# A change to a kernel

A Trainium2 kernel in raw Bass. Each change is traced through the code before it is run; then its result is given, and at the end why.

## The inputs

From the reference program:

~~~python
kernel_name = 'mk_hybrid_d1_jaxref_r4_aa5c6a'
~~~

The reference program's inputs, by name, type and shape:

~~~text
L0_attn_a_x: float32 [4, 1024, 256]
L0_attn_a_M_init: float32 [256, 256]
L0_attn_a_eta_w: float32 [256]
L0_attn_a_eta_b: float32 [1]
L0_attn_a_alpha_w: float32 [256]
L0_attn_a_alpha_b: float32 [1]
L0_attn_a_gate_w: float32 [256]
L0_attn_a_gate_b: float32 [1]
L0_attn_a_vg_w1: float32 [256, 256]
L0_attn_a_vg_w2: float32 [256, 256]
L0_attn_b_Wqkv: float32 [768, 256]
L0_attn_b_bqkv: float32 [768]
L0_attn_b_Wo: float32 [256, 256]
L0_attn_b_bo: float32 [256]
L0_ffn_gate_w: float32 [8, 256]
L0_ffn_w_gate: float32 [8, 256, 352]
L0_ffn_w_up: float32 [8, 256, 352]
L0_ffn_w_down: float32 [8, 352, 256]
L0_ffn_sw_gate: float32 [256, 352]
L0_ffn_sw_up: float32 [256, 352]
L0_ffn_sw_down: float32 [352, 256]
L0_ffn_shared_gate_w: float32 [1, 256]
~~~

## The kernel

This version passes the check below. Parts that the changes do not touch are left out, as marked.

~~~python
import concourse.bass as bass
from concourse import mybir
from contextlib import ExitStack
F32 = mybir.dt.float32
I32 = mybir.dt.int32
U32 = mybir.dt.uint32
BF16 = mybir.dt.bfloat16
ALU = mybir.AluOpType
ACT = mybir.ActivationFunctionType
AX = mybir.AxisListType
P = 128
B, S, D = 4, 1024, 256
TOKENS = B * S
NT = TOKENS // P
KD = D // P
E, TOPK, I = 8, 2, 352
SHARED = E
IP = -(-I // P) * P
KI = IP // P
NBT = (TOKENS * TOPK) // P + E
NB = NBT - 1
SLOTS_ALL = NBT * P
# ... lines 23 to 30 stand in the diff
    sems.append(nc.alloc_semaphore(name))
    return sems[-1]
def release(nc, sems):
    nc.clear_and_free_semaphores(sems)
    nc.all_engine_barrier()
def ffn_phase(nc, tag, X, stats, ident, ones, work, W, weights_loaded, xn_d, ys, store=None):
    ctx = ExitStack()
    sems = []
    ctx.callback(release, nc, sems)
    with ctx:
        sb = lambda n, s, d=F32: ctx.enter_context(nc.sbuf_tensor(f"{tag}_{n}", s, d))
        sem = lambda n: new_semaphore(nc, sems, f"{tag}_{n}")
# ... lines 43 to 45 left out
        row = lambda: work[:, next(rows), :]
        src = [row() for u in range(SRC)]
        srcT = [row().rearrange("p (k t) -> p k t", k=KD) for u in range(2)]
        silu = [sb(f"silu{u}", [P, I]) for u in range(2)]
        hid = [sb(f"hid{u}", [P, IP]) for u in range(2)]
        hidT = [sb(f"hidT{u}", [P, KI, P]) for u in range(2)]
        yb = [row() for u in range(2)]
        mv = sb("mv", [P, NT, 2])
# ... lines 54 to 59 stand in the diff
        one256 = sb("one256", [P, NT * E])
        choices = lambda: row().rearrange("p (t e) -> p t e", e=E)
        eq = choices()
# ... lines 63 to 66 left out
        gap = sb("gap", [P, NT])
        cw = [sb(f"cw{k}", [P, NT]) for k in range(TOPK)]
        sg = sb("sg", [P, NT])
# ... lines 70 to 79 left out
        CH = TOPK * NT
# ... lines 81 to 91 left out
        slots_i = sb("slots_i", [P, NBT, 2], I32)
        ble = sb("ble", [1, NBT, E])
        bex = sb("bex", [1, NBT])
# ... lines 95 to 109 stand in the diff
        T_done = sem("T_done"); srcT_ready = sem("srcT_ready")
        g_done = sem("g_done"); u_done = sem("u_done"); silu_done = sem("silu_done")
        hid_ready = sem("hid_ready"); hT_done = sem("hT_done"); hidT_ready = sem("hidT_ready")
        d_done = sem("d_done"); d_used = sem("d_used")
        y_ready = sem("y_ready")
        y_sent = [sem(f"y_sent{u}") for u in range(SRC)]
# ... lines 116 to 119 left out
        UNROLL = {"shared": 2, "routed": SRC, "late": 2}
        runs = []
        n = 0
        while n < NS:
            k, width = kind(n), UNROLL[kind(n)]
# ... lines 125 to 129 left out
            n += max(times * width, 1)
        tile = lambda n, k: n if k == "shared" else n - NB
        buffer = lambda n0, u, k: (n0 - NA + u) % SRC if k == "routed" else (n0 + u) % 2
# ... lines 133 to 149 stand in the diff
                sp.dma_start(got[:, t, :, :], results[t]).then_inc(got_loaded[t], 16)
            with sp.Fori(1, NT // GS) as tt:
                for s in range(GS):
                    sp.wait_ge(got_used, tt * GS + (s - GS + 1))
                    sp.dma_start(got[:, s, :, :], results[tt * GS + s]).then_inc(got_loaded[s], 16)
# ... lines 155 to 157 left out
        def _(pool):
# ... lines 159 to 165 left out
            nc.gpsimd.affine_select(out=upper[:, :], in_=upper[:, :], compare_op=ALU.is_gt, fill=0.0,
                                    base=0, pattern=[[1, P]], channel_multiplier=-1).then_inc(consts_done, 1)
# ... lines 168 to 171 left out
            nc.gpsimd.iota(dump[:, :], [[P, NBT]], base=ROWS_ALL + P, channel_multiplier=1,
                           allow_small_or_imprecise_dtypes=True).then_inc(consts_done, 1)
            def fetch(j):
                u = j % SRC
                if j >= SRC:
                    pool.wait_ge(y_sent[u], j // SRC * 16)
# ... lines 178 to 182 left out
            def send(j):
                pool.wait_ge(y_ready, j + 1)
                pool.sem_inc(due, 1)
                nc.gpsimd.indirect_dma_start(
# ... lines 187 to 194 stand in the diff
                fetch(j)
            for j in range(NB):
                if j + AHEAD < NB:
                    fetch(j + AHEAD)
                send(j)
            if store is not None:
                out_pt, stored = store
                for t in range(0, NT, GS):
                    pool.wait_ge(got_used, t + GS)
                    pool.dma_start(out_pt[:, t:t + GS, :], X[:, t:t + GS, :]).then_inc(stored, 16)
        @block.scalar
        def _(act):
# ... lines 207 to 220 stand in the diff
            def silu_step(n, u):
                act.wait_ge(g_done, n + 1)
                nc.scalar.activation(silu[u][:, :], psG[u][:, 0:I], ACT.Silu).then_inc(silu_done, 1)
            def y_out(n, s, sent=None):
                act.wait_ge(d_done, n + 1)
                if sent is not None:
                    act.wait_ge(y_sent[(s - 2) % SRC], sent)
# ... lines 228 to 240 stand in the diff
                    y_out(n - 1, j % SRC, None if j < 2 else i * 16 + ((j - 2) // SRC + 1) * 16)
            source_out(0, 0)
            for n0, times, k in runs:
                if n0 == NA - 2:
# ... lines 245 to 252 left out
        def _(dve):
# ... lines 254 to 260 left out
            nc.vector.reciprocal(rstd[:, :], rstd[:, :])
            dve.drain().then_inc(rstd_ready, 1)
# ... lines 263 to 278 stand in the diff
                at = lg[:, :, 0:E] if k == 0 else lg2[:, :, :]
                nc.vector.tensor_reduce(mx[k][:, :], at, AX.X, ALU.max)
                dve.drain()
                nc.vector.tensor_tensor(eq[:, :, :], at, over_e(mx[k]), ALU.is_equal)
                dve.drain()
                nc.vector.tensor_tensor(eq[:, :, :], eq[:, :, :], index, ALU.mult)
                dve.drain()
                nc.vector.tensor_reduce(ix[:, :], eq[:, :, :], AX.X, ALU.min)
                dve.drain()
                nc.vector.tensor_tensor(pk[k][:, :, :], index, over_e(ix), ALU.is_equal)
                dve.drain()
                if k == 0:
                    nc.vector.scalar_tensor_tensor(lg2[:, :, :], pk[0][:, :, :], -3.0e38, lg[:, :, 0:E],
                                                   ALU.mult, ALU.add)
                    dve.drain().then_inc(chosen, 1)
                else:
                    nc.vector.tensor_tensor(both[:, :, :], pk[0][:, :, :], pk[1][:, :, :], ALU.add)
                    nc.vector.tensor_tensor(gap[:, :], mx[0][:, :], mx[1][:, :], ALU.subtract)
                    dve.drain().then_inc(chosen, 1)
            by_e = lambda ap: ap.rearrange("p (t e) -> p e t", e=E)
            def counts():
                dve.wait_ge(rank_done, 1)
# ... lines 301 to 321 left out
            def positions():
# ... lines 323 to 340 left out
            def one_hots(i):
                c = slice(i * PIECE, (i + 1) * PIECE)
                over = lambda v, n: v[:, c, None].to_broadcast([P, PIECE, n])
                if i >= 2:
                    dve.wait_ge(inv_done, i - 1)
                nc.vector.tensor_tensor(hot_j[:, :, :], iota_j[:, None, :].to_broadcast([P, PIECE, NBT]),
                                        over(pos_j, NBT), ALU.is_equal)
                nc.vector.tensor_tensor(hot_p[i % 2][:, :, :], iota_p[:, None, :].to_broadcast([P, PIECE, P]),
                                        over(pos_p, P), ALU.is_equal)
                dve.drain()
                nc.vector.tensor_tensor(hot_id[i % 2][:, :, 0, :], hot_j[:, :, :], over(tile1, NBT), ALU.mult)
                nc.vector.tensor_scalar(hot_id[i % 2][:, :, 1, :], hot_j[:, :, :], lane[:, :], None, ALU.mult)
                dve.drain().then_inc(inv_ready, 1)
            def slots():
                dve.wait_ge(inv_done, CH // PIECE)
# ... lines 356 to 368 left out
            def block_experts():
# ... lines 370 to 374 left out
                nc.vector.tensor_scalar(bexi[:, :], bex[:, :], float(E - 1), None, ALU.min).then_inc(bex_done, 1)
            def hidden(n, u):
                dve.wait_ge(u_done, n + 1)
                dve.wait_ge(silu_done, n + 1)
                nc.vector.tensor_tensor(hid[u][:, 0:I], silu[u][:, :], psU[u][:, 0:I], ALU.mult).then_inc(hid_ready, 1)
# ... lines 380 to 382 left out
            def add_shared(n, u, t):
                dve.wait_ge(d_done, n + 1)
                nc.vector.scalar_tensor_tensor(X[:, t, :], psD[:, 0:D], sg[:, bass.ds(t, 1)], X[:, t, :],
                                               ALU.mult, ALU.add).then_inc(d_used, 1)
            def source(n, u, t, sent):
                if sent:
# ... lines 389 to 394 stand in the diff
                    for i in range(2):
                        if k == 0:
                            dve.wait_ge(got_loaded[s + i], count)
                        last = nc.vector.scalar_tensor_tensor(X[:, t + i, :], got[:, s + i, k, :],
# ... lines 399 to 403 left out
                if store is None:
                    for i in range(2):
                        nc.vector.bn_stats(stats[:, t + i, :], X[:, t + i, :])
            def step(n, n0, u, k, between=None):
# ... lines 408 to 436 stand in the diff
            with dve.Fori(EARLY // GS, NT // GS) as tt:
                for s in range(0, GS, 2):
                    combine(tt * GS + s, s, tt * 16 + 16)
        @block.tensor
        def _(pe):
            def transpose_rows(bank, u):
# ... lines 443 to 470 stand in the diff
                nc.tensor.matmul(psR[0], upper[:, :], flat, start=True, stop=True)
                nc.tensor.matmul(psR[1], ones[:, :], flat, start=True, stop=True).then_inc(rank_done, 1)
            def inverse(i):
                pe.wait_ge(inv_ready, i + 1)
                for c in range(PIECE):
                    last = nc.tensor.matmul(psI, hot_p[i % 2][:, c, :], hot_id[i % 2][:, c, :, :].rearrange("p a j -> p (a j)"),
                                            start=(i == 0 and c == 0), stop=(i == CH // PIECE - 1 and c == PIECE - 1))
                last.then_inc(inv_done, 1)
            def rows_in(n, b, k, loaded):
                if k == "routed":
                    pe.wait_ge(src_loaded[b], loaded)
                else:
# ... lines 483 to 501 stand in the diff
                    pe.wait_ge(hidT_ready, n)
                for k in range(KI):
                    last = nc.tensor.transpose(psH[:, k * P:(k + 1) * P], hid[u][:, k * P:(k + 1) * P], ident[:, :])
                last.then_inc(hT_done, 1)
            def down(n, u, e, before):
# ... lines 507 to 509 left out
                elif before == "routed":
                    pe.wait_ge(y_ready, n - NA)
# ... lines 512 to 517 left out
            def expert(n, k):
                if k != "routed":
                    return SHARED
                return pe.value_load(bexi[0:1, bass.ds(n - NA, 1)], min_val=0, max_val=E - 1)
            def step(n, n0, u, k, i=0, known=None, more=False):
                here = n0 + u
# ... lines 524 to 529 stand in the diff
                    loaded = None
                    if nk == "routed":
# ... lines 532 to 548 stand in the diff
                if n0 == NA:
                    pe.wait_ge(bex_done, 1)
                if times:
                    with pe.Fori(0, times) as i:
# ... lines 553 to 562 left out
NC = S // CHUNK
HALVES = P // CHUNK
# ... lines 565 to 567 left out
def memory_phase(nc, tag, X, x_loaded, stats, ident, ones, work, m0T, w1T, w2T, weights_loaded, rates_w, rates_b, gate_w, gate_b, later_loads):
    ctx = ExitStack()
    sems = []
    ctx.callback(release, nc, sems)
    with ctx:
        sb = lambda n, s, d=F32: ctx.enter_context(nc.sbuf_tensor(f"{tag}_{n}", s, d))
        sem = lambda n: new_semaphore(nc, sems, f"{tag}_{n}")
# ... lines 575 to 590 left out
        half = sb("half", [P, HALVES])
# ... lines 592 to 599 left out
        gate = sb("gate", [P, NC, B]); dec = sb("dec", [P, NC, B]); cdec = sb("cdec", [P, NC, B])
        beta = sb("beta", [P, NC, B]); boc = sb("boc", [P, NC, B]); rc = sb("rc", [P, NC, B])
        c2 = sb("c2", [P, NC, B]); coef = sb("coef", [P, NC, 2, B]); kk = sb("kk", [P, NC, B])
        A = [sb(f"A{v}", [P, B]) for v in range(2)]; n2 = sb("n2", [P, B]); n2c = sb("n2c", [P, B]); cA = sb("cA", [P, B])
# ... lines 604 to 609 left out
        ps = [ctx.enter_context(nc.psum_tensor(f"{tag}_ps{i}", [P, 512], F32)) for i in range(8)]
        psO = [ps[0:2], ps[2:4]]; psU = ps[4:6]; psE = ps[6]; psF = ps[7]
        psT, psM, psG, psK = ps[0:2], ps[2], ps[5:7], ps[7]
        keys = lambda k: km[:, k, 0:ROWS]
        TB = NT // B
# ... lines 615 to 657 left out
        def _(act):
            nc.scalar.preload_act_table(ACT.Sqrt)
            def scales(b):
                tiles = slice(b * TB, (b + 1) * TB)
# ... lines 662 to 695 left out
            def step(tq, v, first=False):
                t = tq * 4 + v
                q, c = v // 2, v % 2
                if not first:
                    act.wait_ge(f_done, tq * 8 + (-4 if q == 0 else 0))
                for o in range(KD):
                    act.wait_ge(o_done, t * KD + (o + 1))
                    nc.scalar.copy(y[q][:, o, :, c, :], psO[c][o][:, 0:B * XC].rearrange("p (b x) -> p b x", b=B)[:, :, 0:CHUNK]
                                   ).then_inc(y_copied, 1)
                for j in range(KD):
                    act.wait_ge(us_ready, t * KD + (j + 1))
                    nc.scalar.activation(h[q][:, j, :, c, :], h[q][:, j, :, c, :], ACT.Silu).then_inc(h_ready, 1)
                act.wait_ge(ER_done, t + 1)
                nc.scalar.copy(Erow[0:ROWS, :], psE[0:ROWS, D:2 * D]).then_inc(Erow_ready, 1)
# ... lines 710 to 715 left out
        def _(dve):
# ... lines 717 to 719 left out
            def scales(b):
                tiles = slice(b * TB, (b + 1) * TB)
# ... lines 722 to 743 left out
            def normalise(t, u):
                nc.vector.tensor_scalar(xn[u][:, :], X[:, t, :], mv[:, t, 0:1], rstd[:, bass.ds(t, 1)],
                                        ALU.subtract, ALU.mult).then_inc(n_ready, 1)
# ... lines 747 to 821 left out
            def step(tq, v, no_result, first=False):
                t = tq * 4 + v
                q, c = v // 2, v % 2
                scale = A[v % 2]
# ... lines 826 to 900 left out
        def _(pe):
# ... lines 902 to 967 left out
            def step(tq, v, no_result, first=False, last_step=False):
                t = tq * 4 + v
                q, c = v // 2, v % 2
                if not first:
                    pe.wait_ge(Erow_ready, t)
                for o in range(KD):
                    nc.tensor.matmul(psO[v % 2][o][:, 0:B * XC], Erow[:, o * P:(o + 1) * P],
                                     G[:, t, :, :].rearrange("p b c -> p (b c)"), start=False, stop=True).then_inc(o_done, 1)
                if not last_step:
                    if not first:
                        pe.wait_ge(ye_ready, t)
                    first_memory(t + 1, v + 1, 0)
                pe.wait_ge(y_copied, t * KD + KD)
                if not first:
                    pe.wait_ge(n2_ready, t)
                for j in range(KD):
                    for o in range(KD):
                        last = nc.tensor.matmul(psU[j][:, 0:B * CHUNK], w1T[:, o, j * P:(j + 1) * P],
                                                y[q][:, o, :, c, :], start=(o == 0), stop=(o == KD - 1))
                    last.then_inc(u_done, 1)
                if not last_step:
                    first_memory(t + 1, v + 1, 1)
                if not no_result:
                    result_hidden(tq, v, 0)
                    result_outputs(tq, v, 0)
                pe.wait_ge(hs_ready, t * KD + KD)
                for o in range(KD):
                    for j in range(KD):
                        last = nc.tensor.matmul(psE[:, o * B:(o + 1) * B], w2s[:, j, o * P:(o + 1) * P], hs[:, j, :],
                                                start=(j == 0), stop=(j == KD - 1))
                last.then_inc(e_done, 1)
                if not no_result:
                    result_hidden(tq, v, 1)
                pe.wait_ge(ET_ready, t + 1)
                for o in range(KD):
                    last = nc.tensor.matmul(psE[0:ROWS, D + o * P:D + (o + 1) * P], ET[:, o, :, :].rearrange("p t b -> p (t b)"),
                                            ident[:, :], start=True, stop=True)
                last.then_inc(ER_done, 1)
                pe.wait_ge(prods_ready, t + 1)
                nc.tensor.matmul(psU[1][:, 256:256 + 2 * B], ones[:, :], prods[:, :, :].rearrange("p q b -> p (q b)"),
                                 start=True, stop=True).then_inc(pq_done, 1)
                if not no_result:
                    result_outputs(tq, v, 1)
# ... lines 1011 to 1023 left out
HEADS, HD = 16, 16
GROUP = 4
NG = HEADS // GROUP
CT = 4
CW = CT * P
NCH = TOKENS // CW
QT = S // P
# ... lines 1031 to 1037 left out
SLOTS = 2 * QT
# ... lines 1039 to 1080 left out
        last = nc.tensor.matmul(out[j:j + 32, :], stationary[:, j:j + 32], moving, start=True, stop=True,
                                tile_position=(0, j), skip_group_check=True)
# ... lines 1083 to 1107 left out
        last = nc.tensor.matmul(bank[0:GROUP * 3, q * P:(q + 1) * P],
                                a.mx3[:, v * (QT // 2) + q, :, :].rearrange("p r c -> p (r c)"),
                                identb[:, :], start=True, stop=True)
# ... lines 1111 to 1119 left out
    ctx = ExitStack()
# ... lines 1121 to 1123 left out
        sb = lambda n, s, d=F32: ctx.enter_context(nc.sbuf_tensor(f"{tag}_{n}", s, d))
        sem = lambda n: new_semaphore(nc, sems, f"{tag}_{n}")
# ... lines 1126 to 1128 left out
def qkv_phase(nc, tag, X, stats, ident, identb, wqk, wv, bqk, bv, bo, weights_loaded, a, qk_d, v_d):
    ctx = ExitStack()
    sems = []
    ctx.callback(release, nc, sems)
    with ctx:
        sb = lambda n, s, d=F32: ctx.enter_context(nc.sbuf_tensor(f"{tag}_{n}", s, d))
        sem = lambda n: new_semaphore(nc, sems, f"{tag}_{n}")
# ... lines 1136 to 1138 left out
        NM = 2 * KD
# ... lines 1140 to 1142 left out
        ps = [ctx.enter_context(nc.psum_tensor(f"{tag}_ps{i}", [P, 512], F32)) for i in range(6)]
        psT, psQ, psV = ps[0:2], ps[2:4], ps[4:6]
# ... lines 1145 to 1152 left out
        BESIDE, MAX_AT = 3, NM + CT
# ... lines 1154 to 1160 left out
        def _(sp):
            for c in range(NCH):
                u = c % 2
                b, half = divmod(c, NCH // B)
# ... lines 1165 to 1321 left out
    first = (s + LEAD) % SLOTS * SHARE
# ... lines 1323 to 1329 left out
def units_before(b, g, s):
    uses = lambda g, s: len(taken_along(b, g, s)[2]) + (s in SUMS_T)
    here = sum(uses(gg, x) for gg in range(g) for x in range(SLOTS)) + sum(uses(g, x) for x in range(s))
# ... lines 1333 to 1340 left out
def scores_phase(nc, tag, ident, identb, a, qk_d, v_d, O):
    ctx = ExitStack()
    sems = []
    ctx.callback(release, nc, sems)
    with ctx:
        sb = lambda n, s, d=F32: ctx.enter_context(nc.sbuf_tensor(f"{tag}_{n}", s, d))
        sem = lambda n: new_semaphore(nc, sems, f"{tag}_{n}")
# ... lines 1348 to 1382 left out
        def _(act):
            nc.scalar.preload_act_table(ACT.Exp)
            def exps(b, g, s, r, first=False):
# ... lines 1386 to 1389 left out
                nc.scalar.activation(pt[s % 2][:, r, :], psE[use % E_BANKS][:, :], ACT.Exp,
                                     scale=HD ** -0.5).then_inc(p_ready, 1)
# ... lines 1392 to 1414 left out
        def _(dve):
            nc.vector.memset(psO[:, :], 0.0).then_inc(psO_cleared, 1)
            def divide(b, g, h, use, bank):
# ... lines 1418 to 1421 left out
                tiles = bass.ds(b * QT + h * (QT // 2), QT // 2)
# ... lines 1423 to 1426 left out
            def slots(b, g, which, first=False):
                for s in which:
                    use, bank = units_before(b, g, s)
                    nb, ng, which_max = taken_along(b, g, s)
                    for v in which_max:
                        dve.wait_ge(s_done, use + 1)
                        maximum_reduction(nc, a, psS[bank], ng, v).then_inc(s_used, 1)
                        use, bank = use + 1, 1 - bank
# ... lines 1435 to 1447 left out
            use, bank = units_before(B - 1, NG - 1, SLOTS)
            divide(B - 1, NG - 1, 1, use, bank)
        @block.tensor
        def _(pe):
# ... lines 1452 to 1461 left out
            def scores(b, g, s, r, first=False):
                half, kt = divmod(s, QT)
                bank = bank_of_exps(b, g, exps_of(b, g).index((s, r)), first)
                by_columns(nc, bank[:, :], ks[g][0:MROWS, r, kt * P:(kt + 1) * P],
                           qs[g][0:MROWS, r, half * HALF:(half + 1) * HALF]).then_inc(e_done, 1)
            def sums(b, g, s, part, first=False):
                half, kt = divmod(s, QT)
# ... lines 1469 to 1480 left out
            def unit(b, g, s, ng, v, use, bank, first=False):
                if not (first and use < 2):
                    pe.wait_ge(s_used, use - 1)
                maximum_products(nc, a, psS[bank], ng, v).then_inc(s_done, 1)
# ... lines 1485 to 1490 left out
            def slots(b, g, which, first=False, last=False):
                nb, ng = following(b, g)
                pb, pg = (b, g - 1) if g else (b - 1, NG - 1)
                for s in which:
                    use, bank = units_before(b, g, s)
# ... lines 1496 to 1505 left out
                    for part in range(2):
                        scores(b, g, s, 2 * part, first and s == 0)
                        for v in units[part:part + 1]:
                            unit(b, g, s, mg, v, use, bank, first)
                            use, bank = use + 1, 1 - bank
# ... lines 1511 to 1532 left out
            use, bank = units_before(B - 1, NG - 1, SLOTS)
            sums_T(B - 1, NG - 1, 1, use, bank)
def out_projection_phase(nc, tag, X, stats, ident, wo, weights_loaded, O):
    ctx = ExitStack()
    sems = []
    ctx.callback(release, nc, sems)
    with ctx:
        sb = lambda n, s, d=F32: ctx.enter_context(nc.sbuf_tensor(f"{tag}_{n}", s, d))
        sem = lambda n: new_semaphore(nc, sems, f"{tag}_{n}")
        o = [sb(f"o{u}", [P, D]) for u in range(4)]
        oT = [sb(f"oT{u}", [P, KD, P]) for u in range(2)]
        psT = [ctx.enter_context(nc.psum_tensor(f"{tag}_psT{u}", [P, 512], F32)) for u in range(2)]
# ... lines 1545 to 1548 left out
        def _(act):
            def rows_out(t, u):
                act.wait_ge(T_done, t + 1)
                nc.scalar.copy(oT[u % 2][:, :, :].rearrange("p k t -> p (k t)"), psT[u % 2][:, 0:D]).then_inc(oT_ready, 1)
            for u in range(4):
                nc.scalar.copy(o[u][:, :], O[:, u, :]).then_inc(o_copied, 1)
            with act.Fori(0, NT // 4 - 1) as tt:
                for u in range(4):
                    rows_out(tt * 4 + u, u)
                    nc.scalar.copy(o[u][:, :], O[:, tt * 4 + (u + 4), :]).then_inc(o_copied, 1)
# ... lines 1559 to 1561 left out
        def _(dve):
            with dve.Fori(0, NT // 4) as tt:
                for u in range(4):
                    t = tt * 4 + u
                    dve.wait_ge(y_done, t + 1)
                    nc.vector.tensor_tensor(X[:, t, :], X[:, t, :], psY[u % 2][:, 0:D], ALU.add).then_inc(y_used, 1)
# ... lines 1568 to 1570 left out
        def _(pe):
# ... lines 1572 to 1587 left out
            pe.wait_ge(*weights_loaded)
# ... lines 1589 to 1591 left out
            with pe.Fori(0, NT // 4 - 1) as tt:
                for u in range(4):
                    t = tt * 4 + (3 + u)
                    transposes(t + 1, u)
# ... lines 1596 to 1602 stand in the diff
            return where.enter_context(nc.sbuf_tensor(name, shape, dtype))
        X = alloc(ctx, "X", [P, NT, D])
        stats = alloc(ctx, "stats", [P, NT, 6])
# ... lines 1606 to 1612 stand in the diff
        ys = nc.dram_tensor("expert_rows", [ROWS_ALL + SLOTS_ALL, D], F32).ap()
        qk_d = nc.dram_tensor("query_key_parts", [2, 3, B, D, S], BF16).ap()
        v_d = nc.dram_tensor("values", [B, NG, P, QT, GROUP * VC], F32).ap()
        sem = lambda n: ctx.enter_context(nc.semaphore(n))
        x_loaded = [sem(f"x_loaded{q}") for q in range(B)]; memory_loaded = sem("memory_loaded"); moe_loaded = sem("moe_loaded"); experts_loaded = sem("experts_loaded")
        attention_loaded = sem("attention_loaded"); zero_ready = sem("zero_ready")
        ident_ready = sem("ident_ready"); stored = sem("stored"); wo_loaded = sem("wo_loaded")
        def load_down(sp, down, loaded):
            sp.dma_start(down[:, 0:I // P, :, :], down_a).then_inc(loaded, 16)
            sp.dma_start(down[0:I % P, I // P, :, :], down_b).then_inc(loaded, 16)
        first_half = ExitStack()
        with first_half:
            M0 = alloc(first_half, "M0", [P, KD, D])
            W1 = alloc(first_half, "W1", [P, KD, D]); W2 = alloc(first_half, "W2", [P, KD, D])
# ... lines 1627 to 1636 stand in the diff
                    sp.dma_start(dst[:, :, :], src).then_inc(attention_loaded, 16)
                sp.dma_start(Bqk[:, :], bqk).then_inc(attention_loaded, 16)
                sp.dma_start(Bv[:, :], bv.to_broadcast([P, D])).then_inc(attention_loaded, 16)
                sp.dma_start(Bo[:, :], bo.to_broadcast([P, D])).then_inc(attention_loaded, 16)
            with nc.Block() as block:
                @block.sync
                def _(sp):
                    for q, loaded in enumerate(x_loaded):
                        tiles = slice(q * NT // len(x_loaded), (q + 1) * NT // len(x_loaded))
                        sp.dma_start(X[:, tiles, :], x[:, tiles, :]).then_inc(loaded, 16)
                    for dst, src in ((M0, m0T), (W1, w1T), (W2, w2T), (Rw, rates_w)):
                        sp.dma_start(dst[:, :, :], src).then_inc(memory_loaded, 16)
                    sp.dma_start(Rb[ROWS:, :], rates_b).then_inc(memory_loaded, 16)
                    sp.dma_start(Gw[:, :], gate_w).then_inc(memory_loaded, 16)
# ... lines 1651 to 1657 left out
                def _(pool):
                    nc.gpsimd.memset(ident[:, :], 0.0).then_inc(ident_ready, 1)
                    pool.wait_ge(ident_ready, 1)
                    nc.gpsimd.affine_select(out=ident[:, :], in_=ident[:, :], compare_op=ALU.not_equal, fill=1.0,
                                            base=0, pattern=[[-1, P]], channel_multiplier=1).then_inc(ident_ready, 1)
# ... lines 1663 to 1675 stand in the diff
                    nc.vector.memset(W["down"][I % P:P, I // P, :, :], 0.0)
                    dve.drain().then_inc(zero_ready, 1)
# ... lines 1678 to 1684 stand in the diff
            ffn_phase(nc, "moe2", X, stats, ident, ones, work, W, (experts_loaded, 16 * 3), xn_d, ys, (out, stored))
def kernel(**inputs):
    import numpy as np
# ... lines 1688 to 1691 left out
    att = lambda n: a["L0_attn_b_" + n]
    moe = lambda n: a["L0_ffn_" + n]
    tiles = lambda w: w.reshape(-1, P, w.shape[-1]).transpose(1, 0, 2)
# ... lines 1695 to 1701 stand in the diff
        "m0T": tiles(mem("M_init").T), "w1T": tiles(mem("vg_w1").T), "w2T": tiles(mem("vg_w2").T),
# ... lines 1703 to 1712 stand in the diff
        "bv": bqkv[:, 2].reshape(1, D), "bo": att("bo").reshape(1, D),
    }
# ... lines 1715 to 1724 left out
~~~

## The check

Each version is built for the chip and then run in the instruction-level simulator with its race detector on. The run must end, and the outputs must be finite and agree with the reference within bounds. A version can fail by a data race, a semaphore race, a deadlock, NaN or inf, wrong values, a read of memory that it has not written, or a refusal by the build. The simulator fills memory that was never written with NaN and refuses most reads of bytes that still belong to an earlier tile.

## Change 1, to the kernel above

~~~diff
--- before.py
+++ after.py
@@ -23,8 +23,11 @@
 ROWS_ALL = TOPK * TOKENS
 SRC = 6
 AHEAD = 4
-NA = 16
+LOOK = 8
+BESIDE = (TOKENS // P - LOOK) // LOOK
+NA = LOOK + 16
 PIECE = 8
+GU = 2 * I
 NS = NT + NB
 EPS = 1e-5
 def new_semaphore(nc, sems, name):
@@ -54,6 +57,9 @@
         rstd = sb("rstd", [P, NT])
         eps = sb("eps", [P, 1])
         lg = sb("lg", [P, NT, E + 1])
+        EX = NT - LOOK
+        extra_T = [row().rearrange("p (k t) -> p k t", k=KD) for u in range(2)]
+        half_gate = sb("half_gate", [P, NT]); half_gap = sb("half_gap", [P, NT])
         iota8 = sb("iota8", [P, E])
         upper = sb("upper", [P, P])
         iotab = sb("iotab", [1, NBT])
@@ -95,15 +101,15 @@
         bexi = sb("bexi", [1, NBT], I32)
         ps = [ctx.enter_context(nc.psum_tensor(f"{tag}_ps{i}", [P, 512], F32)) for i in range(8)]
         psT, psH, psG, psU, psD = ps[0], ps[1], ps[2:4], ps[4:6], ps[6]
-        psL = ps[2]
+        psL = ps[7]
         psR = (ps[7][:, 0:NT * E], ps[7][:, NT * E:2 * NT * E])
         psI = ps[7][:, 0:2 * NBT]
         consts_done = sem("consts_done"); ones_set = sem("ones_set")
         var_done = sem("var_done"); std_done = sem("std_done"); rstd_ready = sem("rstd_ready")
-        l_src = sem("l_src"); l_T = sem("l_T"); l_srcT = sem("l_srcT"); l_lg = sem("l_lg"); lg_ready = sem("lg_ready")
-        sg_done = sem("sg_done"); chosen = sem("chosen"); rank_done = sem("rank_done"); cw_done = sem("cw_done")
+        x_src = sem("x_src"); x_T = sem("x_T"); x_srcT = sem("x_srcT"); l_lg = sem("l_lg"); lg_ready = sem("lg_ready")
+        sg_done = sem("sg_done"); sg_all = sem("sg_all"); chosen = sem("chosen"); rank_done = sem("rank_done"); cw_done = sem("cw_done")
         bex_done = sem("bex_done"); slots_ready = sem("slots_ready"); inv_ready = sem("inv_ready"); inv_done = sem("inv_done")
-        xn_stored = [sem(f"xn_stored{u}") for u in range(AHEAD)]
+        xn_stored = [sem(f"xn_stored{u}") for u in range(SRC)]
         due = sem("due")
         src_ready = sem("src_ready")
         src_loaded = [sem(f"src_loaded{u}") for u in range(SRC)]
@@ -133,17 +139,19 @@
         sent_by = lambda u: 16 * len(range(u, NB, SRC))
         ROUNDS = NB // SRC
         PEELED = 6 + NB % 2
-        FOUND = 4 + CH // PIECE + 1
+        FOUND = LOOK + 4 + CH // PIECE + 1
         EARLY = min(NT, 2 * (NT - NA - 2)) // GS * GS
         block = ctx.enter_context(nc.Block())
         @block.sync
         def _(sp):
             results = ys[0:ROWS_ALL, :].rearrange("(k t p) d -> t p k d", k=TOPK, p=P)
-            with sp.Fori(0, NT // AHEAD) as tt:
-                for u in range(AHEAD):
-                    sp.wait_ge(l_src, tt * AHEAD + (u + 1))
-                    sp.dma_start(xn_d.rearrange("(t p) d -> t p d", p=P)[tt * AHEAD + u], src[u][:, :]
-                                 ).then_inc(xn_stored[u], 16)
+            kept = xn_d.rearrange("(t p) d -> t p d", p=P)
+            for n in range(LOOK):
+                sp.wait_ge(src_ready, n + 1)
+                sp.dma_start(kept[n], src[n % 2][:, :]).then_inc(xn_stored[n % 2], 16)
+                for x in range(n * BESIDE, (n + 1) * BESIDE):
+                    sp.wait_ge(x_src, x + 1)
+                    sp.dma_start(kept[LOOK + x], src[2 + x % 4][:, :]).then_inc(xn_stored[2 + x % 4], 16)
             for u in range(SRC):
                 sp.wait_ge(y_sent[u], sent_by(u))
             for t in range(GS):
@@ -187,8 +195,8 @@
                     out=ys, out_offset=bass.IndirectOffsetOnAxis(ap=slots_i[:, j, 1:2].bitcast(U32), axis=0),
                     in_=yb[j % 2][:, :], in_offset=None).then_inc(y_sent[j % SRC], 16)
             pool.wait_ge(slots_ready, 1)
-            for u in range(AHEAD):
-                pool.wait_ge(xn_stored[u], 16 * (NT // AHEAD))
+            for u in range(SRC):
+                pool.wait_ge(xn_stored[u], 16 * (LOOK // 2 if u < 2 else EX // 4))
             for j in range(AHEAD):
                 if j < 2:
                     pool.wait_ge(T_done, NA - 1 + j)
@@ -207,14 +215,16 @@
             nc.scalar.preload_act_table(ACT.Sqrt)
             act.wait_ge(var_done, 1)
             nc.scalar.activation(rstd[:, :], mv[:, :, 1], ACT.Sqrt, bias=eps[:, :]).then_inc(std_done, 1)
-            nc.scalar.preload_act_table(ACT.Sigmoid)
-            with act.Fori(0, NT // 2) as tt:
-                for u in range(2):
-                    act.wait_ge(l_T, tt * 2 + (u + 1))
-                    nc.scalar.copy(srcT[u][:, :, :].rearrange("p k t -> p (k t)"), ps[u][:, 0:D]).then_inc(l_srcT, 1)
-            act.wait_ge(lg_ready, 1)
-            nc.scalar.activation(sg[:, :], lg[:, :, E], ACT.Sigmoid).then_inc(sg_done, 1)
             nc.scalar.preload_act_table(ACT.Silu)
+            def extra_out(x):
+                act.wait_ge(x_T, x + 1)
+                nc.scalar.copy(extra_T[x % 2][:, :, :].rearrange("p k t -> p (k t)"), psT[:, 0:D]).then_inc(x_srcT, 1)
+            def logits_out(n, u):
+                nc.scalar.copy(lg[:, n, :], psG[u][:, I:I + E + 1])
+                nc.scalar.activation(half_gate[:, n:n + 1], psG[u][:, I + E:I + E + 1], ACT.Tanh, scale=0.5).then_inc(sg_done, 1)
+            def gates_out():
+                act.wait_ge(lg_ready, 1)
+                nc.scalar.activation(half_gate[:, LOOK:], lg[:, LOOK:, E], ACT.Tanh, scale=0.5).then_inc(sg_all, 1)
             def source_out(n, u):
                 act.wait_ge(T_done, n + 1)
                 nc.scalar.copy(srcT[u][:, :, :].rearrange("p k t -> p (k t)"), psT[:, 0:D]).then_inc(srcT_ready, 1)
@@ -228,13 +238,21 @@
                 nc.scalar.copy(yb[s % 2][:, :], psD[:, 0:D]).then_inc(y_ready, 1)
             def choice_weights():
                 act.wait_ge(chosen, 2)
-                nc.scalar.activation(cw[0][:, :], gap[:, :], ACT.Sigmoid)
-                nc.scalar.activation(cw[1][:, :], gap[:, :], ACT.Sigmoid, scale=-1.0).then_inc(cw_done, 1)
-                nc.scalar.preload_act_table(ACT.Silu)
+                nc.scalar.activation(half_gap[:, :], gap[:, :], ACT.Tanh, scale=0.5).then_inc(cw_done, 1)
             def step(n, n0, u, k, i=0):
+                look = k == "shared" and n < LOOK
+                if look:
+                    extra_out(n * BESIDE)
                 silu_step(n, (n0 + u) % 2)
+                if look:
+                    logits_out(n, n % 2)
+                    extra_out(n * BESIDE + 1)
                 if n0 + u + 1 < NS:
                     source_out(n + 1, (n0 + u + 1) % 2)
+                if look:
+                    extra_out(n * BESIDE + 2)
+                if n0 + u == LOOK + 1:
+                    gates_out()
                 before = n0 + u - 1
                 if NA <= before and (k == "routed" or before < LAST):
                     j = before - NA
@@ -263,16 +281,31 @@
             def normalise(u, t):
                 return nc.vector.tensor_scalar(src[u][:, 0:D], X[:, t, :], mv[:, t, 0:1], rstd[:, bass.ds(t, 1)],
                                                ALU.subtract, ALU.mult)
-            for t in range(AHEAD):
-                normalise(t, t).then_inc(l_src, 1)
-            with dve.Fori(1, NT // AHEAD) as tt:
-                for u in range(AHEAD):
-                    dve.wait_ge(l_T, tt * AHEAD + (u + 1 - AHEAD))
-                    dve.wait_ge(xn_stored[u], tt * 16)
-                    normalise(u, tt * AHEAD + u).then_inc(l_src, 1)
-            dve.wait_ge(l_lg, 1)
-            nc.vector.tensor_copy(lg[:, :, :].rearrange("p t e -> p (t e)"), psL[:, 0:NT * (E + 1)])
-            dve.drain().then_inc(lg_ready, 1)
+            def extra(x):
+                if x >= 4:
+                    dve.wait_ge(x_T, x - 3)
+                    dve.wait_ge(xn_stored[2 + x % 4], x // 4 * 16)
+                normalise(2 + x % 4, LOOK + x).then_inc(x_src, 1)
+            def gate_of(n):
+                dve.wait_ge(sg_done, n + 1)
+                nc.vector.tensor_scalar(sg[:, n:n + 1], half_gate[:, n:n + 1], 0.5, 0.5, ALU.mult, ALU.add)
+                dve.drain()
+            def gates_of_rest():
+                dve.wait_ge(sg_all, 1)
+                nc.vector.tensor_scalar(sg[:, LOOK:], half_gate[:, LOOK:], 0.5, 0.5, ALU.mult, ALU.add)
+                dve.drain()
+            def choose_first():
+                dve.wait_ge(l_lg, 1)
+                dve.wait_ge(consts_done, 2)
+                nc.vector.tensor_copy(lg[:, LOOK:, :].rearrange("p t e -> p (t e)"), psL[:, 0:EX * (E + 1)])
+                dve.drain().then_inc(lg_ready, 1)
+                choose(0)
+                gates_of_rest()
+            def choice_weights():
+                dve.wait_ge(cw_done, 1)
+                nc.vector.tensor_scalar(cw[0][:, :], half_gap[:, :], 0.5, 0.5, ALU.mult, ALU.add)
+                nc.vector.tensor_scalar(cw[1][:, :], half_gap[:, :], -0.5, 0.5, ALU.mult, ALU.add)
+                dve.drain()
             def choose(k):
                 over_e = lambda v: v[:, :, None].to_broadcast([P, NT, E])
                 index = iota8[:, None, :].to_broadcast([P, NT, E])
@@ -389,6 +422,8 @@
                     dve.wait_ge(y_sent[u], sent_by(u))
                 else:
                     dve.wait_ge(T_done, n - 1)
+                if isinstance(n, int) and 2 <= n < LOOK + 2:
+                    dve.wait_ge(xn_stored[u], n // 2 * 16)
                 normalise(u, t).then_inc(src_ready, 1)
             def combine(t, s, count):
                 for k in range(TOPK):
@@ -408,29 +443,35 @@
                 ahead, here = n0 + u + 2, n0 + u
                 if ahead < NS and kind(ahead) != "routed":
                     source(n + 2, here % 2, tile(n + 2, kind(ahead)), LAST <= ahead < LAST + 2)
+                if k == "shared" and n < LOOK:
+                    gate_of(n)
                 hidden_out(n, here % 2)
+                if k == "shared" and n < LOOK:
+                    for x in range(n * BESIDE + 4, min(n * BESIDE + 4 + BESIDE, EX)):
+                        extra(x)
                 if here + 1 < NS:
                     hidden(n + 1, (here + 1) % 2)
                 if between is not None:
                     between()
                 if k != "routed":
                     add_shared(n, here % 2, tile(n, k))
-            for u in range(AHEAD):
-                dve.wait_ge(xn_stored[u], 16 * (NT // AHEAD))
             normalise(0, 0).then_inc(src_ready, 1)
+            extra(0)
             normalise(1, 1).then_inc(src_ready, 1)
-            dve.wait_ge(consts_done, 2)
+            for x in range(1, 4):
+                extra(x)
             hidden(0, 0)
-            finding = {0: lambda: choose(0), 1: lambda: choose(1), 2: counts, 3: positions,
+            finding = {LOOK: choose_first, LOOK + 1: lambda: choose(1), LOOK + 2: counts, LOOK + 3: positions,
                        FOUND - 1: block_experts, FOUND: slots}
             for n in range(NA):
-                step(n, n, 0, "shared", finding.get(n, (lambda: one_hots(n - 4)) if 0 <= n - 4 < CH // PIECE else None))
+                i = n - LOOK - 4
+                step(n, n, 0, "shared", finding.get(n, (lambda: one_hots(i)) if 0 <= i < CH // PIECE else None))
             with dve.Fori(0, (NB - PEELED) // 2) as i:
                 for u in range(2):
                     step(i * 2 + (NA + u), NA, u, "routed")
             for n in range(LAST - PEELED, LAST):
                 step(n, n, 0, "routed")
-            dve.wait_ge(cw_done, 1)
+            choice_weights()
             for n in range(LAST, NS):
                 t = 2 * (n - LAST - 2)
                 step(n, n, 0, "late", (lambda: combine(t, t % GS, 16 * (t // GS + 1))) if 0 <= t < EARLY else None)
@@ -443,28 +484,21 @@
                 for k in range(KD):
                     last = nc.tensor.transpose(bank[:, k * P:(k + 1) * P], src[u][:, k * P:(k + 1) * P], ident[:, :])
                 return last
-            def logits_in(t, b, first=False):
-                pe.wait_ge(l_src, t + 1)
-                if not first:
-                    pe.wait_ge(l_srcT, t - 1)
-                transpose_rows(ps[b % 2], b).then_inc(l_T, 1)
-            def logits(t, u):
-                pe.wait_ge(l_srcT, t + 1)
+            def extra_in(x):
+                pe.wait_ge(x_src, x + 1)
+                n, i = divmod(x, BESIDE)
+                if x:
+                    pe.wait_ge(x_srcT, x)
+                if x == 0 or i == BESIDE - 1:
+                    pe.wait_ge(srcT_ready, 1 if x == 0 else n + 2)
+                transpose_rows(psT, 2 + x % 4).then_inc(x_T, 1)
+            def extra_logits(x):
+                pe.wait_ge(x_srcT, x + 1)
                 for k in range(KD):
-                    nc.tensor.matmul(psL[:, bass.ds(t * (E + 1), E + 1)], srcT[u][:, k, :],
-                                     W["router"][:, k, :], start=(k == 0), stop=(k == KD - 1))
-            pe.wait_ge(weights_loaded[0], weights_loaded[1])
-            logits_in(0, 0, True)
-            logits_in(1, 1, True)
-            with pe.Fori(0, NT // AHEAD - 1) as tt:
-                for u in range(AHEAD):
-                    logits(tt * AHEAD + u, u % 2)
-                    logits_in(tt * AHEAD + (u + 2), (u + 2) % AHEAD)
-            for t in range(NT - AHEAD, NT):
-                logits(t, t % 2)
-                if t + 2 < NT:
-                    logits_in(t + 2, (t + 2) % AHEAD)
-            pe.drain().then_inc(l_lg, 1)
+                    last = nc.tensor.matmul(psL[:, x * (E + 1):(x + 1) * (E + 1)], extra_T[x % 2][:, k, :],
+                                            W["gate_up"][:, k, (E + 1) * GU:], start=(k == 0), stop=(k == KD - 1))
+                if x == EX - 1:
+                    last.then_inc(l_lg, 1)
             def ranks():
                 pe.wait_ge(chosen, 2)
                 flat = both[:, :, :].rearrange("p t e -> p (t e)")
@@ -483,19 +517,29 @@
                     pe.wait_ge(src_ready, tile(n, k) + 1)
                 if not (isinstance(n, int) and n == 0):
                     pe.wait_ge(srcT_ready, n)
+                if isinstance(n, int) and 0 < n <= LOOK:
+                    pe.wait_ge(x_srcT, (n - 1) * BESIDE + 2)
                 transpose_rows(psT, b).then_inc(T_done, 1)
             def gate_up(n, u, e):
                 pe.wait_ge(srcT_ready, n + 1)
-                if isinstance(n, int) and n < 2:
-                    pe.wait_ge(lg_ready, 1)
-                else:
+                if not (isinstance(n, int) and n < 2):
                     pe.wait_ge(hid_ready, n - 1)
+                if isinstance(n, int) and 2 <= n < LOOK + 2:
+                    pe.wait_ge(sg_done, n - 1)
+                shared = isinstance(e, int) and e == SHARED
+                look = isinstance(n, int) and n < LOOK
                 for half, (bank, done) in enumerate(((psG, g_done), (psU, u_done))):
+                    first = I * (1 - half) if shared else I * half
+                    width = I + E + 1 if look and half == 0 else I
                     for k in range(KD):
-                        last = nc.tensor.matmul(bank[u][:, 0:I], srcT[u][:, k, :],
-                                                W["gate_up"][:, k, e, half * I:(half + 1) * I],
+                        last = nc.tensor.matmul(bank[u][:, 0:width], srcT[u][:, k, :],
+                                                W["gate_up"][:, k, bass.ds(e * GU + first, width)],
                                                 start=(k == 0), stop=(k == KD - 1))
                     last.then_inc(done, 1)
+                    if look:
+                        extra_logits(n * BESIDE + half)
+                        if half == 0:
+                            extra_in(n * BESIDE + 1)
             def hidden_T(n, u):
                 pe.wait_ge(hid_ready, n + 1)
                 if not (isinstance(n, int) and n == 0):
@@ -524,6 +568,10 @@
                 here_e, before_e = known if known is not None else (expert(n, k), None)
                 if here:
                     hidden_T(n - 1, (here - 1) % 2)
+                if 0 < here <= LOOK:
+                    extra_logits(n * BESIDE - 1)
+                if here < LOOK:
+                    extra_in(n * BESIDE)
                 gate_up(n, here % 2, here_e)
                 if here + 1 < NS:
                     nk = kind(here + 1)
@@ -532,17 +580,20 @@
                         j = here + 1 - NA
                         loaded = i * 16 + (j // SRC + 1) * 16
                     rows_in(n + 1, buffer(here + 1, 0, nk), nk, loaded)
-                if 6 <= here < 6 + CH // PIECE:
-                    inverse(here - 6)
-                if here == 3:
+                if LOOK + 6 <= here < LOOK + 6 + CH // PIECE:
+                    inverse(here - LOOK - 6)
+                if here == LOOK + 3:
                     ranks()
                 next_e = expert(n + 1, kind(here + 1)) if more else None
                 if here and before_e is None:
                     before_e = expert(n - 1, kind(here - 1))
                 if here:
                     down(n - 1, (here - 1) % 2, before_e, kind(here - 2) if here >= 2 else None)
+                if here < LOOK:
+                    extra_in(n * BESIDE + 2)
                 return next_e, here_e
             rows_in(0, 0, "shared", None)
+            pe.wait_ge(weights_loaded[0], weights_loaded[1])
             known = None
             looped = [n0 for n0, times, k in runs if times]
             for n0, times, k in runs:
@@ -1596,7 +1647,7 @@
                     product(t, (3 + u) % 4)
             product(NT - 1, 3)
 def memory_moe_attention_moe_kernel(nc, x, m0T, w1T, w2T, rates_w, rates_b, gate_w, gate_b,
-                                    gate_up, down_a, down_b, router, wqk, wv, wo, bqk, bv, bo, out):
+                                    gate_up, down_a, down_b, wqk, wv, wo, bqk, bv, bo, out):
     ctx = ExitStack()
     with ctx:
         def alloc(where, name, shape, dtype=F32):
@@ -1606,7 +1657,7 @@
         ident = alloc(ctx, "ident", [P, P]); identb = alloc(ctx, "identb", [P, P], BF16)
         ones = alloc(ctx, "ones", [P, P])
         work = alloc(ctx, "work", [P, NT, D])
-        W = {"router": alloc(ctx, "W_router", [P, KD, E + 1])}
+        W = {}
         Wqk = alloc(ctx, "Wqk", [P, KD, 2 * D]); Wv = alloc(ctx, "Wv", [P, KD, D])
         Bqk = alloc(ctx, "Bqk", [P, 2 * KD]); Bv = alloc(ctx, "Bv", [P, D]); Bo = alloc(ctx, "Bo", [P, D])
         xn_d = nc.dram_tensor("normalised_rows", [TOKENS, D], F32).ap()
@@ -1627,10 +1678,9 @@
             Rw = alloc(first_half, "Rw", [P, KD, 2]); Rb = alloc(first_half, "Rb", [ROWS + 2, 1])
             Gw = alloc(first_half, "Gw", [P, KD]); Gb = alloc(first_half, "Gb", [P, 1])
             W["down"] = alloc(first_half, "W_down1", [P, KI, E + 1, D])
-            W["gate_up"] = alloc(first_half, "W_gate_up1", [P, KD, E + 1, 2 * I])
+            W["gate_up"] = alloc(first_half, "W_gate_up1", [P, KD, (E + 1) * GU + E + 1])
             def later_loads(sp):
-                sp.dma_start(W["router"][:, :, :], router).then_inc(moe_loaded, 16)
-                sp.dma_start(W["gate_up"][:, :, :, :], gate_up).then_inc(moe_loaded, 16)
+                sp.dma_start(W["gate_up"][:, :, :], gate_up).then_inc(moe_loaded, 16)
                 sp.wait_ge(zero_ready, 1)
                 load_down(sp, W["down"], moe_loaded)
                 for dst, src in ((Wqk, wqk), (Wv, wv)):
@@ -1663,13 +1713,13 @@
                     pool.wait_ge(ident_ready, 2)
                     nc.gpsimd.tensor_copy(identb[:, :], ident[:, :])
             memory_phase(nc, "mem", X, x_loaded, stats, ident, ones, work, M0, W1, W2, (memory_loaded, 16 * 7), Rw, Rb, Gw, Gb, later_loads)
-            ffn_phase(nc, "moe1", X, stats, ident, ones, work, W, (moe_loaded, 16 * 4), xn_d, ys)
+            ffn_phase(nc, "moe1", X, stats, ident, ones, work, W, (moe_loaded, 16 * 3), xn_d, ys)
         attention_phase(nc, "att", X, stats, ident, identb, Wqk, Wv, Bqk, Bv, Bo, (attention_loaded, 16 * 5),
                         qk_d, v_d, work)
         second_half = ExitStack()
         with second_half:
             W["down"] = alloc(second_half, "W_down2", [P, KI, E + 1, D])
-            W["gate_up"] = alloc(second_half, "W_gate_up2", [P, KD, E + 1, 2 * I]); Wo = alloc(second_half, "Wo", [P, KD, D])
+            W["gate_up"] = alloc(second_half, "W_gate_up2", [P, KD, (E + 1) * GU + E + 1]); Wo = alloc(second_half, "Wo", [P, KD, D])
             with nc.Block() as block:
                 @block.vector
                 def _(dve):
@@ -1678,7 +1728,7 @@
                 @block.sync
                 def _(sp):
                     sp.dma_start(Wo[:, :, :], wo).then_inc(wo_loaded, 16)
-                    sp.dma_start(W["gate_up"][:, :, :, :], gate_up).then_inc(experts_loaded, 16)
+                    sp.dma_start(W["gate_up"][:, :, :], gate_up).then_inc(experts_loaded, 16)
                     sp.wait_ge(zero_ready, 2)
                     load_down(sp, W["down"], experts_loaded)
             out_projection_phase(nc, "out", X, stats, ident, Wo, (wo_loaded, 16), work)
@@ -1695,7 +1745,9 @@
     wqkv = att("Wqkv").reshape(HEADS, 3, HD, D)
     bqkv = att("bqkv").reshape(HEADS, 3, HD)
     experts = lambda n: np.concatenate([moe("w_" + n), moe("sw_" + n)[None]])
-    gate_up = np.concatenate([experts("gate"), experts("up")], axis=2)
+    routed = np.concatenate([moe("w_gate"), moe("w_up")], axis=2).transpose(1, 0, 2).reshape(D, E * GU)
+    router = np.concatenate([moe("gate_w"), moe("shared_gate_w")]).T
+    gate_up = np.concatenate([routed, moe("sw_up"), moe("sw_gate"), router], axis=1)
     down = experts("down")
     arrays = {
         "x": mem("x").reshape(NT, P, D).transpose(1, 0, 2),
@@ -1703,10 +1755,9 @@
         "rates_w": tiles(np.stack([mem("eta_w"), mem("alpha_w")], 1)),
         "rates_b": np.concatenate([mem("eta_b"), mem("alpha_b")]).reshape(2, 1),
         "gate_w": mem("gate_w").reshape(KD, P).T, "gate_b": mem("gate_b").reshape(1, 1),
-        "gate_up": gate_up.reshape(E + 1, KD, P, 2 * I).transpose(2, 1, 0, 3),
+        "gate_up": tiles(gate_up),
         "down_a": down[:, :I // P * P].reshape(E + 1, I // P, P, D).transpose(2, 1, 0, 3),
         "down_b": down[:, I // P * P:].transpose(1, 0, 2),
-        "router": tiles(np.concatenate([moe("gate_w"), moe("shared_gate_w")]).T),
         "wqk": tiles(wqkv[:, 0:2].transpose(3, 1, 0, 2).reshape(D, 2 * D)),
         "wv": tiles(wqkv[:, 2].transpose(2, 0, 1).reshape(D, D)), "wo": tiles(att("Wo").T),
         "bqk": bqkv[:, 0:2].transpose(1, 0, 2).reshape(2 * KD, P).T,
~~~

### Trace

1. The diff, in order.
 - Constants: `LOOK=8`, `BESIDE=(32-8)/8=3`, `NA=24`, `GU=704`; NB=71, NS=103.
 - Buffers: `extra_T` (two work rows), `half_gate`, `half_gap`; `EX=24`. `psL` moves from bank 2 to bank 7. New semaphores `x_src`, `x_T`, `x_srcT`, `sg_all`; `xn_stored` grows to 6.
 - SP: storing of rows is unrolled. Pool: final counts change.
 - ACT: Sigmoid becomes Tanh, with `extra_out`, `logits_out`, `gates_out`.
 - DVE: `extra`, `gate_of`, `choose_first`, `choice_weights`, shifted `finding`.
 - PE: `extra_in`, `extra_logits`, wide gate matmul, shifted `ranks` and `inverse`.
 - Weights: router is appended to `gate_up`, and load counts become 3.

2. Layout. `gate_up` has 8·704 routed columns, then sw_up, sw_gate, router: 5632+352+352+9=6345, and the tile has `(E+1)*GU+E+1`=6345. For e=8, half 0, first=352: columns 5984..6344 with width 361, i.e. sw_gate and then the router. Half 1 starts at 5632, sw_up. Routed e=7, half 1 ends at 4928+704=5632, in bounds. `extra_logits` reads from 9·704=6336, nine columns, the router. The widest output is 361 fp32, inside one bank. Late steps use SHARED as an int, so they take the swapped order too.

3. Load counts. moe1 receives gate_up, down_a, down_b: 48 = 16·3. moe2 already waited 48 and its loads are the same three. The PE waits for the weights after the first transpose, before any matmul that uses them.

4. Is `psT` overwritten before ACT empties it? PE order: `rows_in(0)`; extra_in(0) waits `srcT_ready` 1; extra_in(1) waits `x_srcT` 1; rows_in(1) waits `x_srcT` (1-1)·3+2=2; extra_in(2) waits `srcT_ready` 2. Middle, n=3: in(9) waits x_srcT 9, in(10) waits 10, rows_in(4) waits 11, in(11) waits srcT_ready 5. Last, n=7: rows_in(8) waits 23, in(23) waits srcT_ready 9. In step 8 extra_logits(23) waits x_srcT 24, ahead of rows_in(9), which has no such wait of its own. Every overwrite follows its read.

5. Is `extra_T[x%2]` rewritten while a matmul reads it? extra_out(x) waits x_T x+1, and the PE issues logits(x-2) before in(x). The Trainium skill (TensorE) states that matmuls complete in program order, so the increment from in(x) covers that reader.

6. `src` slots and stores. extra(x) uses slot 2+x%4 and for x≥4 waits `x_T` x-3 (transpose x-4 done) and `xn_stored` x//4·16. At x=4: 1 and 16; x=23: 20 and 80, five stores in slot 5 (x=3,7,11,15,19). Rows: source(n), n=2..9, waits n//2·16; at n=9 that is 64, the stores of 1,3,5,7. Each slot has only one store in flight per semaphore. Totals are 4 for slots 0,1 and 6 for 2..5, equal to Pool's `LOOK // 2` and `EX // 4`. Store targets 0..7 and 8..31 cover all 32 tiles.

7. Can Pool's gather overwrite an extra slot that the PE still reads? Pool first waits `slots_ready`; that follows choose_first, which waits `l_lg`, incremented after all extra transposes. For j<2 it waits T_done 23 and 24, rows 22 and 23 in slots 0 and 1. Closed.

8. Bank 2/3 reads by ACT. `logits_out(n)` reads psG[n%2] columns 352:361 after silu_step's g_done. gate_up(n+2) waits `hid_ready` n+1 and, for n+2 in 2..9, `sg_done` n+1. That covers all n in 0..7. The lg copy has no increment, but the tanh behind it on ACT has; the Trainium skill gives ScalarE a strict FIFO queue, and the removed cw[0]/cw[1] pair used the same form.

9. Bank 7. Logit groups for x each run k=0,1 back to back; x=0 uses columns 0..8, x=23 uses 207..215. `start` clears bits and not data, so finished groups keep their sums. DVE copies 216 columns after l_lg. psR is written after `chosen` 2, later than that copy; psI follows inv_ready as before.

10. Deadlock: DVE step 8 waits `sg_all`, yet ACT gives it in step 9. ACT needs g_done 10 (PE step 9) and T_done 11. PE step 9 needs hid_ready 9 (DVE step 7), sg_done 8, and src_ready 11, made by source(10) at the head of DVE step 8. `lg_ready` is incremented before gates_of_rest. PE down(8) comes after rows_in(10). No cycle.

11. Extras for progress. DVE step n makes x=3n+4..3n+6 after hidden_out(n), which needs hidden_T(n) at the head of PE step n+1. PE step n+1 needs 3n+3 (made one step earlier), then 3n+4 and 3n+5. SP needs x_src 3n+3 in pass n, available by step n-1. extra(3n+6) in step n needs store 3n+2, in SP pass n, whose inputs exist. ACT order (3n, silu, logits, 3n+1, source, 3n+2) matches the PE order. First and last trips advance.

12. Search pipeline. `ranks` at here 11 against `counts` at 10; one_hots at 12..19; inverse at 14..21; block_experts at 20, slots at 21. Each offset equals the old one plus 8. NA=24 keeps parity, so buffer and T_done formulas hold. EARLY=min(32,12) rounded by GS; the late steps are 8, t reaches 10, and the remaining tiles go to the Fori.

13. Values. sigmoid(z)=0.5·tanh(z/2)+0.5; cw[1] uses -0.5, giving sigmoid(-gap). gate_of(n) and gates_of_rest write sg with a drain before add_shared reads it. `half_gap` is written after chosen 2 and read after cw_done. lg[:, 0:8] is complete for choose once gate_of(7) has passed. All 32 extras and look tiles have logits: 8+24.

14. Rows of `work` and run splitting. Two more `row()` calls draw on the rows of `work`; the count is in omitted lines. How shared steps are split into runs is also omitted, though ACT now compares `n < LOOK`. Neither can be decided here. SBUF growth is two [P, 32] tiles, small.

15. Weighing. No printed line gives a failure. The riskiest new access is the shared `psT`, closed by the waits on x_srcT (n-1)·3+2 and srcT_ready n+2; next is the bank-3/2 gate column read, closed by `sg_done` n-1. The residue is the omitted row count and run split. The forecast is a pass.

Verdict before the run: it passes the check (chance of passing: 77 in 100).

### Result

The version passed the check. It also gave the right result on a Trainium2 chip.

## Why change 1 passed

A near version failed with a data race:

~~~text
RaceCondition: Single-core race (core 0)
READ(W_gate_up1) without proper synchronization with prior op WRITE(W_gate_up1) that updates moe_loaded to 16, but this READ only waited on moe_loaded >= 0. The prior op is SDMA packets on HWDGE queue of SP (qSPDynamicHW) engines 0,1,2,3,4,5,6,7,8,9,10,11,12,13,14,15 (#11 on engine 0).
Prior Instruction I-94 :  SP DMACopy out=[dt.float32@W_gate_up1_set:[[12690, 128], [1, 12690]]] in=[dt.float32@in_gate_up_dram_set:[[12690, 128], [1, 12690]]] queue=qSPDynamicHW mode=Copy oob_is_err=True cce_op=AluOpType.bypass single_packet=False ant_dge_precooked=True  update:S[moe_loaded]+=16
[cut]
~~~

From that version to this one:

~~~diff
--- before.py
+++ after.py
@@ -594,4 +594,5 @@
                 return next_e, here_e
             rows_in(0, 0, "shared", None)
+            pe.wait_ge(weights_loaded[0], weights_loaded[1])
             known = None
             looped = [n0 for n0, times, k in runs if times]
~~~

One place that is easy to break is the hand-over of the weights. The change deletes the router loop that opened the PE stream, and with it the `pe.wait_ge(weights_loaded[0], weights_loaded[1])` that stood in front of it. From then on the first reader of `W["gate_up"]` on the PE is the gate matmul of `gate_up(0, …)`, followed by `extra_logits(0)`. The same wait now stands after `rows_in(0, 0, "shared", None)`. That call only transposes `src` with `ident`, so it needs no weights.

The near version lacks only this line. Its message names READ(W_gate_up1) against the SP DMA that raises `moe_loaded` to 16, with the reader having waited only for `moe_loaded` >= 0. The 12690 elements per partition are 2·6345, the new tile with the router columns. The message does not name the reader; likely it is the first gate matmul.

`src_ready`, `srcT_ready` and `x_srcT` order activations and say nothing about the load. The deciding rule comes from the message and from the Trainium skill on DMA: data has landed only when the full completion count has arrived. Here that is 16·3 for gate_up, down_a and down_b, which matches `(moe_loaded, 16 * 3)`.

The trace in hindsight. The forecast was right. Step 3 decided it: it counts 48 for three loads and places the PE wait after the first transpose and before any matmul that uses weights. It gives this little weight, and step 15 ranks shared `psT` as the riskiest access, while the near run shows the weight wait is what fails when absent. The recount agrees: 6345 columns, `x_srcT` 23 before `rows_in(8)`, 80 at x=23, columns 207 to 215, one_hots at 12 to 19, inverse at 14 to 21. Step 14 rested on left-out lines, the number of `work` rows and the split of runs; the pass settles both.

To carry over. When a prologue loop is deleted and its work is merged into the main loop, list the waits inside it and in front of it and check that each DMA-loaded tile still has a wait for its full count before the new first read.
